# A change to a kernel

A Trainium2 kernel in Tile for eight cores. Each change is traced through the code before it is run; then its result is given, and at the end why.

## The inputs

From the reference program:

~~~python
kernel_name = 'mk_seq_postln_d1_jaxref_r4_ce2c85'
~~~

The reference program's inputs, by name, type and shape, before any split over the cores:

~~~text
L0_attn_x: bfloat16 [1, 4096, 256]
L0_attn_W_in: bfloat16 [1024, 256]
L0_attn_W_conv: bfloat16 [512, 1, 4]
L0_attn_b_conv: bfloat16 [512]
L0_attn_W_dt: bfloat16 [512, 512]
L0_attn_b_dt: bfloat16 [512]
L0_attn_W_B: bfloat16 [16, 512]
L0_attn_W_C: bfloat16 [16, 512]
L0_attn_A_log: bfloat16 [512, 16]
L0_attn_W_out: bfloat16 [256, 512]
L0_ffn_router_weight: bfloat16 [32, 256]
L0_ffn_e_score_bias: bfloat16 [32]
L0_ffn_gate_up_proj: bfloat16 [32, 256, 256]
L0_ffn_down_proj: bfloat16 [32, 256, 128]
L0_ffn_shared_gate_w: bfloat16 [256, 256]
L0_ffn_shared_up_w: bfloat16 [256, 256]
L0_ffn_shared_down_w: bfloat16 [256, 256]
~~~

## The kernel

This version passes the check below.

~~~python
from contextlib import nullcontext
import numpy as np
from concourse import mybir
import concourse.bass as bass
F = mybir.dt.float32
B = mybir.dt.bfloat16
ALU = mybir.AluOpType
AF = mybir.ActivationFunctionType
GROUPS = [list(range(8))]
NJ = 4
ALL = ("core_a", "core_b", "hbm")
def input_shard_spec():
    return {"L0_ffn_gate_up_proj": (ALL, None, None), "L0_ffn_down_proj": (ALL, None, None)}
def _consts():
    k = np.arange(128)
    ident = np.eye(128, dtype=np.float32)
    ysel = np.zeros((128, 4, 32), np.float32)
    for g in range(4):
        ysel[:, g, :] = (8 * g + k[:, None] // 16) == np.arange(32)[None, :]
    mask = np.ones((8, NJ), np.float32)
    mask[0, 0] = 0.0
    return ident, ysel.reshape(128, -1), mask
def _weave(main, sides):
    live = [[g, at, rate, 0.0] for g, at, rate in sides]
    for i, _ in enumerate(main):
        for s in live:
            if i >= s[1] and s[0] is not None:
                s[3] += s[2]
                while s[3] >= 1.0 and s[0] is not None:
                    s[3] -= 1.0
                    if next(s[0], "end") == "end":
                        s[0] = None
    rest = [s[0] for s in live if s[0] is not None]
    while rest:
        rest = [g for g in rest if next(g, "end") != "end"]
class _InOrder:
    def __init__(self, tc, eng):
        self.tc, self.eng, self.on = tc, eng, False
    def __getattr__(self, name):
        fn = getattr(self.eng, name)
        def call(*a, **k):
            r = fn(*a, **k)
            if self.on:
                self.tc.keep_in_program_order(r)
            return r
        return call
def kernel(tc, ins, outs):
    nc = tc.nc
    V, G, S, P = (_InOrder(tc, e) for e in (nc.vector, nc.gpsimd, nc.scalar, nc.tensor))
    Y = nc.sync
    I = {k.replace("L0_", ""): v for k, v in ins.items()}
    x = I["attn_x"]
    out = outs[0]
    ident_c, ysel_c, mask_c = _consts()
    ident_d = nc.inline_tensor(ident_c, name="c_ident")
    ysel_d = nc.inline_tensor(ysel_c, name="c_ysel")
    mask_d = nc.inline_tensor(mask_c, name="c_mask")
    with (
        tc.sbuf_pool(name="w", bufs=1) as wp,
        tc.sbuf_pool(name="st", bufs=2) as st,
        tc.sbuf_pool(name="fr", bufs=1) as fr,
        tc.sbuf_pool(name="sc", bufs=3) as sc,
        tc.sbuf_pool(name="bk", bufs=1) as bk,
        tc.psum_pool(name="py", bufs=1) as py,
        tc.psum_pool(name="pm", bufs=5) as pm,
        tc.psum_pool(name="pa", bufs=2) as pa,
    ):
        wz = wp.tile([128, 128], B, name="wz")
        V.memset(wz[:], 0.0)
        wu = py.tile([128, 128], F, name="wu", tag="yp")
        for _ in range(40):
            P.matmul(wu[:], wz[:], wz[:], start=True, stop=True)
        identf = wp.tile([128, 128], F, name="identf")
        S.dma_start(out=identf[:], in_=ident_d[:])
        win_n = st.tile([128, 4, 256], B, name="win_n", tag="gn", bufs=2)
        wi = I["attn_W_in"][:, :].rearrange("(c p) h -> p c h", p=128)
        S.dma_start(out=win_n[:], in_=wi[:, 0:4])
        warm = wp.tile([128, 1], F, name="warm")
        S.activation(warm[:], wz[:, 0:1], AF.Tanh)
        pid = Y.partition_id()
        xn = wp.tile([128, NJ, 256], B, name="xn")
        x4 = x[0].rearrange("(j r p) h -> r p j h", j=NJ, r=8)
        xsrc = x4[bass.ds(pid, 1)].rearrange("a p j h -> (a p) j h")
        Y.dma_start(out=xn[:, 0:1], in_=xsrc[:, 0:1])
        xh = wp.tile([NJ, 3, 256], B, name="xh")
        xf = x[0]
        xm = xf.rearrange("(m i) h -> m i h", i=128)[:, 125:128, :]
        Y.dma_start(out=xh[1:NJ], in_=xm[bass.ds(pid + 7, 3, 8)])
        Y.dma_start(out=xh[0:1], in_=xf[bass.ds(((pid + 7) % 8) * 128 + 125, 3), :].unsqueeze(0))
        mk = wp.tile([NJ, 1], F, name="mk")
        Y.dma_start(out=mk[:], in_=mask_d[bass.ds(pid, 1), :].rearrange("a p -> p a"))
        Y.dma_start(out=xn[:, 1:NJ], in_=xsrc[:, 1:NJ])
        wconv = wp.tile([128, 4, 4], B, name="wconv")
        S.dma_start(out=wconv[:], in_=I["attn_W_conv"][:, 0, :].rearrange("(b p) k -> p b k", p=128))
        wdt_n = st.tile([128, 4, 512], B, name="wdt_n", tag="gn4", bufs=1)
        S.dma_start(out=wdt_n[:], in_=I["attn_W_dt"][:, :].rearrange("(c p) h -> p c h", p=128))
        brow = wp.tile([1, 2, 512], B, name="brow")
        Y.dma_start(out=brow[:, 0, :], in_=I["attn_b_conv"][:].unsqueeze(0))
        Y.dma_start(out=brow[:, 1, :], in_=I["attn_b_dt"][:].unsqueeze(0))
        wbc_n = st.tile([32, 512], B, name="wbc_n", bufs=1)
        Y.dma_start(out=wbc_n[0:16, :], in_=I["attn_W_B"][:, :])
        Y.dma_start(out=wbc_n[16:32, :], in_=I["attn_W_C"][:, :])
        alog = wp.tile([8, 128], B, name="alog")
        al = I["attn_A_log"][:, :].flatten().rearrange("(b s a q) -> s b a q", b=4, s=8, a=2)
        for a_ in range(2):
            Y.dma_start(out=alog[4 * a_:4 * a_ + 4, :], in_=al[bass.ds(pid, 1), :, a_, :].rearrange("s b q -> (s b) q"))
        winz_n = st.tile([128, 4, 256], B, name="winz_n", tag="gn", bufs=2)
        Y.dma_start(out=winz_n[:], in_=wi[:, 4:8])
        ident = wp.tile([128, 128], B, name="ident")
        V.tensor_copy(ident[:], identf[:])
        ev = [0]
        def evac(dst, src):
            ev[0] += 1
            if ev[0] % 2:
                V.tensor_copy(dst, src)
            else:
                S.copy(dst, src)
        def tbank():
            return pm.tile([128, 8, 128], B, name="tb", tag="mm")
        winT = wp.tile([128, 2, 2, 512], B, name="winT")
        def prep_win(half, src):
            t = tbank()
            for k in range(2):
                for c in range(4):
                    P.transpose(t[:, 4 * k + c, :], src[:, c, 128 * k:128 * k + 128], ident[:])
            t = t[:].rearrange("p (k c) m -> p k c m", k=2)
            o = winT[:, half].rearrange("p k (c m) -> p k c m", c=4)
            S.copy(o[:, :, 0:2], t[:, :, 0:2])
            (S.copy if half else V.tensor_copy)(o[:, :, 2:4], t[:, :, 2:4])
        xT = wp.tile([128, 2, NJ, 131], B, name="xT")
        def prep_x(j0, j1):
            t = tbank()
            for j in range(j0, j1):
                for k in range(2):
                    P.transpose(t[:, 4 * k + j, :], xn[:, j, 128 * k:128 * k + 128], ident[:])
            V.tensor_copy(xT[:, :, j0:j1, 3:131], t[:].rearrange("p (k j) m -> p k j m", k=2)[:, :, j0:j1])
        prep_x(0, 1)
        prep_win(0, win_n)
        def widen(parts):
            t = pm.tile([128, 4, 128], F, name="tw", tag="mm")
            for slot, part in enumerate(parts):
                n = part.shape[0]
                P.matmul(t[:, slot, :], part, ident[0:n, :], start=True, stop=True)
            return t
        V.tensor_scalar(xh[:], xh[:], mk[:], None, ALU.mult)
        for k in range(2):
            t = widen([xh[:, i, 128 * k:128 * k + 128] for i in range(3)])
            evac(xT[:, k, :, 0:3], t[:, 0:3, 0:NJ].rearrange("p i j -> p j i"))
        wcf = wp.tile([128, 4, 4], F, name="wcf")
        V.tensor_copy(wcf[:], wconv[:])
        dg = wp.tile([128, 4, 4, 128], B, name="dg")
        for b in range(4):
            for k in range(4):
                (V if k < 2 else G).tensor_scalar(dg[:, b, k, :], ident[:], wcf[:, b, k:k + 1], None, ALU.mult)
        wdtT = wp.tile([128, 4, 512], B, name="wdtT")
        wbcT = wp.tile([128, 4, 2, 8, 16], B, name="wbcT")
        def prep_front():
            for cc in range(2):
                t = tbank()
                for c2 in range(2):
                    for o in range(4):
                        ci = 2 * cc + c2
                        P.transpose(t[:, 4 * c2 + o, :], wdt_n[:, o, 128 * ci:128 * ci + 128], ident[:])
                evac(wdtT[:, 2 * cc:2 * cc + 2, :].rearrange("p c (o m) -> p (c o) m", o=4), t[:])
            t = widen([wbc_n[:, 128 * c:128 * c + 128] for c in range(4)])
            for i in range(2):
                (V.tensor_copy if i else S.copy)(wbcT[:, :, i], t[:, 0:4, 16 * i:16 * i + 16].unsqueeze(2).to_broadcast([128, 4, 8, 16]))
        V.tensor_scalar(brow[:, 1, :], brow[:, 1, :], 2.0, None, ALU.mult)
        ones1 = wp.tile([1, 128], B, name="ones1")
        V.memset(ones1[:], 1.0)
        mhalf = wp.tile([128, 1], F, name="mhalf")
        V.memset(mhalf[:], -0.5)
        aneg = wp.tile([128, 8], F, name="aneg")
        def prep_late():
            t = widen([alog[:]])
            S.activation(aneg[:], t[:, 0, 0:8], AF.Exp)
            V.tensor_scalar(aneg[:], aneg[:], -1.0, None, ALU.mult)
        last = {"exp": None, "silu": None}
        def after(ins):
            return tc.issue_after(ins) if ins is not None else nullcontext()
        recvs, bcs = [], []
        recv2 = fr.tile([128, 2, 8, 128], F, name="recv2")
        def front(j):
            xi2 = fr.tile([128, 2, 4, 131], B, name="xi2", tag="xi2")
            xi_hi, xi_lo = xi2[:, 0], xi2[:, 1]
            for b2 in range(2):
                ps = pm.tile([128, 2, 256], F, name="xi_ps", tag="mm")
                for b in range(2):
                    bb = 2 * b2 + b
                    for k in range(2):
                        P.matmul(ps[:, b, 0:131], winT[:, 0, k, 128 * bb:128 * bb + 128], xT[:, k, j, :],
                                 start=(k == 0), stop=(k == 1))
                S.copy(xi_hi[:, 2 * b2:2 * b2 + 2, :], ps[:, :, 0:131])
                V.tensor_tensor(xi_lo[:, 2 * b2:2 * b2 + 2, :], ps[:, :, 0:131], xi_hi[:, 2 * b2:2 * b2 + 2, :], ALU.subtract)
            yield
            if j == 0:
                prep_x(1, NJ)
                prep_front()
            ca = pm.tile([128, 4, 128], F, name="ca", tag="mm")
            for b in range(4):
                P.matmul(ca[:, b, :], brow[:, 0, 128 * b:128 * b + 128], ones1[:], start=True, stop=False)
                for q, xi in enumerate((xi_hi, xi_lo)):
                    for k in range(4):
                        P.matmul(ca[:, b, :], dg[:, b, k, :], xi[:, b, k:k + 128], start=False, stop=(q == 1 and k == 3))
            if j == 0:
                for _ in range(30):
                    P.matmul(wu[:], wz[:], wz[:], start=True, stop=True)
            th = fr.tile([128, 4, 128], F, name="th", tag="xi2")
            with after(last["exp"] if j == 1 else None):
                S.activation(th[:], ca[:], AF.Tanh, scale=0.5)
            yield
            u2 = fr.tile([128, 4, 128], F, name="u2")
            V.scalar_tensor_tensor(u2[:], th[:], 1.0, ca[:], ALU.add, ALU.mult)
            uh = fr.tile([128, 4, 128], B, name="uh")
            ul = fr.tile([128, 4, 128], B, name="ul")
            V.tensor_copy(uh[:], u2[:])
            (G if j else V).tensor_tensor(ul[:], u2[:], uh[:], ALU.subtract)
            yield
            dtp = pm.tile([128, 4, 128], F, name="dtp", tag="mm")
            for b in range(4):
                P.matmul(dtp[:, b, :], brow[:, 1, 128 * b:128 * b + 128], ones1[:], start=True, stop=False)
                for q, uu in enumerate((uh, ul)):
                    for c in range(4):
                        P.matmul(dtp[:, b, :], wdtT[:, c, 128 * b:128 * b + 128], uu[:, c, :], start=False, stop=(q == 1 and c == 3))
            pay = fr.tile([128, 2, 4, 128], F, name="pay")
            S.activation(pay[:, 0], dtp[:], AF.Softplus, scale=0.5)
            bcp = pm.tile([128, 2, 128], F, name="bcp", tag="mm")
            for i in range(2):
                for q, uu in enumerate((uh, ul)):
                    for c in range(4):
                        P.matmul(bcp[:, i, :], wbcT[:, c, i].rearrange("p d n -> p (d n)"), uu[:, c, :], start=(q == 0 and c == 0), stop=(q == 1 and c == 3))
            bcm = fr.tile([128, 2, 128], F, name="bcm")
            S.copy(bcm[:], bcp[:])
            yield
            V.scalar_tensor_tensor(pay[:, 1], u2[:], 0.125, pay[:, 0], ALU.mult, ALU.mult)
            if j == 0:
                prep_late()
            made[j] = (pay, bcm)
            yield
        made = {}
        def send(j):
            pay, bcm = made.pop(j)
            recv = recv2[64 * (j % 2):64 * (j % 2) + 64]
            bce = fr.tile([128, 8, 256], F, name="bce", bufs=2)
            with tc.collective(replica_groups=GROUPS, shared_outs=[recv, bce[:]], sems=3, stream="f") as cc:
                s0, s1, s2 = cc.sems
                n0 = cc.remote_dma_broadcast_einops(recv[:, 0], pay[:, 0], remote_sem=s0, rearrange="R (S p) b f -> S (b p) R f")
                n2 = cc.remote_dma_broadcast_einops(recv[:, 1], pay[:, 1], remote_sem=s2, rearrange="R (S p) b f -> S (b p) R f")
                n1 = cc.remote_dma_broadcast_einops(bce[:], bcm[:].rearrange("p i f -> p (i f)"), remote_sem=s1, repeat="R p f -> S p R f")
                cc.wait_inc(s0, n0, acquire=[recv[:, 0]])
                cc.wait_inc(s2, n2, acquire=[recv[:, 1]])
                cc.wait_inc(s1, n1, acquire=[bce[:]])
            recvs.append(recv)
            bcs.append(bce)
            yield
        hl = [wp.tile([128, 8], F, name=f"hl{i}") for i in range(2)]
        yrs = []
        UNITS = [(j, (0, 1)) for j in range(NJ)]
        PIECES = [(u, g, hf) for u, (j, hfs) in enumerate(UNITS) for g in (0, 4, 1, 5, 2, 6, 3, 7) for hf in hfs]
        def load(i):
            u, g, hf = PIECES[i]
            j = UNITS[u][0]
            rr = slice(4 * hf, 4 * hf + 4)
            dw = sc.tile([128, 2, 512], F, name="dw", bufs=8)
            for k in range(2):
                src = recvs[j][8 * g:8 * g + 8, k, rr, :].rearrange("p r f -> p (r f)")
                Y.dma_start(out=dw[:, k, :], in_=src.unsqueeze(1).to_broadcast([8, 16, 512]))
            ac = 4 * (g % 2) + g // 2
            if True:
                last["exp"] = S.activation(dw[:, 0, :], dw[:, 0, :], AF.Exp, scale=aneg[:, ac:ac + 1]).ins
            return dw
        def on_pool(i):
            return i >= 16 and i % 4 == 3
        def mul(i, dw):
            u, g, hf = PIECES[i]
            d1 = dw[:, 1, :].rearrange("p (r f) -> p r f", r=4)
            bc = bcs[UNITS[u][0]][:].rearrange("p r (k f) -> p r k f", k=2)
            (G if on_pool(i) else V).tensor_tensor(d1, d1, bc[:, 4 * hf:4 * hf + 4, 0, :], ALU.mult)
        ysel = wp.tile([128, 4, 32], F, name="ysel")
        Y.dma_start(out=ysel[:], in_=ysel_d[:, :].rearrange("p (a m) -> p a m", m=32))
        def scan():
            n = len(PIECES)
            ahead = [load(i) for i in range(5)]
            for i in range(4):
                if i < 2 or on_pool(i):
                    mul(i, ahead[i])
            hcs, due = [], []
            for i, (u, g, hf) in enumerate(PIECES):
                j, hfs = UNITS[u]
                nt = 64 * len(hfs)
                rr = slice(4 * hf, 4 * hf + 4)
                if i + 5 < n:
                    ahead.append(load(i + 5))
                if i + 4 < n and on_pool(i + 4):
                    mul(i + 4, ahead[i + 4])
                if i + 2 < n and not on_pool(i + 2):
                    mul(i + 2, ahead[i + 2])
                dw = ahead[i]
                if g == 0 and hf == hfs[0]:
                    yp = py.tile([128, 512], F, name="yp", tag="yp")
                    ysb = sc.tile([64, 8, nt], F, name="ysb", tag="ysb", bufs=1)
                if hf == hfs[0]:
                    init = hl[(u + 1) % 2][:, g:g + 1] if u else 0.0
                h = sc.tile([128, 512], F, name="h", bufs=3)
                V.tensor_tensor_scan(h[:], dw[:, 0, :], dw[:, 1, :], init, ALU.mult, ALU.add)
                init = h[:, 511:512]
                bc = bcs[j][:].rearrange("p r (k f) -> p r k f", k=2)
                hC = sc.tile([128, 512], F, name="hC", bufs=5)
                G.tensor_tensor(hC[:].rearrange("p (r f) -> p r f", r=4), h[:].rearrange("p (r f) -> p r f", r=4), bc[:, rr, 1, :], ALU.mult)
                if hf == hfs[-1] and u < len(UNITS) - 1:
                    G.tensor_copy(hl[u % 2][:, g:g + 1], h[:, 511:512])
                hcs.append((g, hf, hC))
                if len(hcs) == 4:
                    for g_, hf_, hC_ in hcs:
                        r0 = 64 * hf_ + 32 * (g_ // 4)
                        P.matmul(yp[r0:r0 + 32, :], ysel[:, g_ % 4, :], hC_[:], start=(g_ % 4 == 0), stop=(g_ % 4 == 3))
                    hcs = []
                if due and i == due[0][0]:
                    due.pop(0)[1]()
                if g == 7 and hf == hfs[-1]:
                    ends = unit_end(u, yp, ysb)
                    due += [(i + 1, ends[0]), (i + 2, ends[1])]
                yield
            for _, fn in due:
                fn()
        def unit_end(u, yp, ysb):
            def copy():
                S.copy(ysb[:, 0:4, :], yp[0:64, :].rearrange("p (r f) -> p r f", r=4))
                S.copy(ysb[:, 4:8, :], yp[64:128, :].rearrange("p (r f) -> p r f", r=4))
            def send():
                yr = bk.tile([128, 4, 128], F, name="yr", tag="yr", bufs=1)
                with tc.collective(replica_groups=GROUPS, shared_outs=[yr[:]], sems=1, stream="y") as cc:
                    (s0,) = cc.sems
                    n0 = cc.remote_dma_broadcast_einops(yr[:], ysb[:], remote_sem=s0, rearrange="R (b p) S f -> S (R p) b f", sizes={"p": 16})
                    cc.wait_inc(s0, n0, acquire=[yr[:]])
                yrs.append(yr)
            return copy, send
        wall = [wp.tile([128, 8, 768], B, name=f"wall{e}") for e in range(4)]
        wsh = wp.tile([128, 2, 768], B, name="wsh")
        woutT = wp.tile([128, 4, 256], B, name="woutT")
        rT = wp.tile([128, 2, 128], B, name="rT")
        ebias = wp.tile([128, 32], F, name="ebias")
        def prep_moe():
            gn = st.tile([128, 4, 2, 256], B, name="gn", tag="gn4", bufs=1)
            Y.dma_start(out=gn[:], in_=I["ffn_gate_up_proj"][:, :, :].rearrange("e (c p) h -> p e c h", p=128))
            dn = st.tile([128, 4, 2, 128], B, name="dn", tag="gn", bufs=2)
            Y.dma_start(out=dn[:], in_=I["ffn_down_proj"][:, :, :].rearrange("e (c p) i -> p e c i", p=128))
            prep_win(1, winz_n)
            wout_n = st.tile([128, 2, 512], B, name="wout_n", tag="gn", bufs=2)
            Y.dma_start(out=wout_n[:], in_=I["attn_W_out"][:, :].rearrange("(c p) h -> p c h", p=128))
            rt_n = st.tile([32, 256], B, name="rt_n", bufs=1)
            Y.dma_start(out=rt_n[:], in_=I["ffn_router_weight"][:, :])
            ebias_b = st.tile([128, 32], B, name="ebias_b", bufs=1)
            Y.dma_start(out=ebias_b[:], in_=I["ffn_e_score_bias"][:].partition_broadcast(128))
            sd_n = st.tile([128, 2, 256], B, name="sd_n", tag="wbc_n", bufs=1)
            Y.dma_start(out=sd_n[:], in_=I["ffn_shared_down_w"][:, :].rearrange("(c p) h -> p c h", p=128))
            own = st.tile([128, 4, 768], B, name="own", bufs=1)
            yield
            def own_copy(e):
                t = tbank()
                for c in range(2):
                    for k in range(2):
                        P.transpose(t[:, 2 * c + k, :], gn[:, e, c, 128 * k:128 * k + 128], ident[:])
                    P.transpose(t[:, 4 + c, :], dn[:, e, c, :], ident[:])
                S.copy(own[:, e, :], t[:, 0:6, :].rearrange("p q m -> p (q m)"))
            def own_send(e):
                with tc.collective(replica_groups=GROUPS, shared_outs=[wall[e][:]], sems=1, stream="w") as cc:
                    (s0,) = cc.sems
                    n0 = cc.remote_dma_broadcast_einops(wall[e][:], own[:, e, :], remote_sem=s0, repeat="R p f -> S p R f")
                    cc.wait_inc(s0, n0, acquire=[wall[e][:]])
            own_copy(0)
            yield
            own_copy(1)
            own_send(0)
            yield
            own_copy(2)
            yield
            own_copy(3)
            sg_n = st.tile([128, 2, 2, 256], B, name="sg_n", tag="gn4", bufs=1)
            Y.dma_start(out=sg_n[:, 0], in_=I["ffn_shared_gate_w"][:, :].rearrange("(c p) h -> p c h", p=128))
            Y.dma_start(out=sg_n[:, 1], in_=I["ffn_shared_up_w"][:, :].rearrange("(c p) h -> p c h", p=128))
            yield
            t = tbank()
            for b in range(4):
                for c in range(2):
                    P.transpose(t[:, 2 * b + c, :], wout_n[:, c, 128 * b:128 * b + 128], ident[:])
            S.copy(woutT[:].rearrange("p b (c m) -> p (b c) m", c=2), t[:])
            t = widen([rt_n[:, 128 * k:128 * k + 128] for k in range(2)])
            S.copy(rT[:], t[:, 0:2, :])
            V.tensor_copy(ebias[:], ebias_b[:])
            yield
            own_send(1)
            yield
            t = tbank()
            for i in range(2):
                for c in range(2):
                    for k in range(2):
                        P.transpose(t[:, 4 * i + 2 * c + k, :], sg_n[:, c, i, 128 * k:128 * k + 128], ident[:])
            S.copy(wsh[:, :, 0:512], t[:].rearrange("p (e q) m -> p e (q m)", e=2))
            t = tbank()
            for i in range(2):
                for c in range(2):
                    P.transpose(t[:, 2 * i + c, :], sd_n[:, c, 128 * i:128 * i + 128], ident[:])
            S.copy(wsh[:, :, 512:768], t[:, 0:4, :].rearrange("p (e q) m -> p e (q m)", e=2))
            yield
            yield
            own_send(2)
            yield
            yield
            own_send(3)
            yield
        def ln_stats(r, nt):
            stt = bk.tile([nt, 6], F, name="bst", tag="bst")
            V.bn_stats(stt[:], r[:])
            mv = bk.tile([nt, 2], F, name="bmv", tag="bmv")
            V.bn_aggr(mv[:], stt[:])
            ve = bk.tile([nt, 1], F, name="ve", tag="ve")
            V.tensor_scalar(ve[:], mv[:, 1:2], 1e-5, None, ALU.add)
            rs = bk.tile([nt, 1], F, name="rs", tag="rs")
            G.tensor_tensor(rs[:], ve[:], mhalf[0:nt], ALU.pow)
            return mv, rs
        def ln_apply(r, st_, o):
            mv, rs = st_
            V.tensor_scalar(o[:], r[:], mv[:, 0:1], rs[:], ALU.subtract, ALU.mult)
        def back_z(u):
            j, hfs = UNITS[u]
            nt = 64 * len(hfs)
            xTu = xT[:, :, j, 3:131]
            zp = pm.tile([128, 4, nt], F, name="zp", tag="mm")
            for b in range(4):
                for k in range(2):
                    P.matmul(zp[:, b, :], winT[:, 1, k, 128 * b:128 * b + 128], xTu[:, k], start=(k == 0), stop=(k == 1))
            tz = bk.tile([128, 4, nt], F, name="tz", tag="tz", bufs=1)
            S.activation(tz[:], zp[:], AF.Tanh, scale=0.5)
            yield
            sz = st.tile([128, 4, nt], F, name="sz", tag="gn", bufs=2)
            V.scalar_tensor_tensor(sz[:], tz[:], 1.0, zp[:], ALU.add, ALU.mult)
            szs[u] = sz
            yield
        szs = {}
        def back(u):
            j, hfs = UNITS[u]
            nt = 64 * len(hfs)
            xnu = xn[:, j, :]
            final = u == len(UNITS) - 1
            yr, sz = yrs[u], szs[u]
            g2 = bk.tile([128, 4, nt], F, name="g2", tag="tz", bufs=1)
            V.tensor_tensor(g2[:], yr[:], sz[:], ALU.mult)
            gh = bk.tile([128, 4, nt], B, name="gh", tag="gh")
            gl = bk.tile([128, 4, nt], B, name="gl", tag="gl")
            S.copy(gh[:], g2[:])
            yield
            V.tensor_tensor(gl[:], g2[:], gh[:], ALU.subtract)
            op = pa.tile([nt, 256], F, name="op", tag="acc")
            n = 0
            for gg in (gh, gl):
                for b in range(4):
                    P.matmul(op[:], gg[:, b, :], woutT[:, b, :], start=(n == 0), stop=(n == 7))
                    n += 1
            yield
            r = bk.tile([nt, 256], F, name="r", tag="r", bufs=2)
            V.scalar_tensor_tensor(r[:], op[:], 0.5, xnu, ALU.mult, ALU.add)
            ln1 = ln_stats(r, nt)
            yield
            yield
            x1 = bk.tile([nt, 256], F, name="x1", tag="x1", bufs=2)
            ln_apply(r, ln1, x1)
            xtp = pm.tile([128, 2, nt], F, name="xtp", tag="mm")
            for k in range(2):
                P.transpose(xtp[:, k, :], x1[:, 128 * k:128 * k + 128], identf[0:nt, 0:nt])
            xth = bk.tile([128, 2, nt], B, name="xth", tag="xth", bufs=2)
            xtl = bk.tile([128, 2, nt], B, name="xtl", tag="xtl", bufs=2)
            yield
            S.copy(xth[:], xtp[:])
            yield
            V.tensor_tensor(xtl[:], xtp[:], xth[:], ALU.subtract)
            lgw = pm.tile([nt, 128], F, name="lg", tag="mm")
            lg = lgw[:, 0:32]
            n = 0
            for xx in (xth, xtl):
                for k in range(2):
                    P.matmul(lgw[:], xx[:, k, :], rT[:, k, :], start=(n == 0), stop=(n == 3))
                    n += 1
            yield
            ORDER = (0, 1, 2, 3, 4, 5, 6, 7, 8)
            live = {}
            def stage_a(i):
                q = ORDER[i]
                ne = 4 if q < 8 else 2
                W = wall[q // 2][:, 4 * (q % 2):4 * (q % 2) + 4] if q < 8 else wsh
                gp = pm.tile([128, 4, nt], F, name="gp", tag="mm")
                up = pm.tile([128, 4, nt], F, name="up", tag="mm")
                for c, pt in enumerate((gp, up)):
                    for e in range(ne):
                        for k in range(2):
                            o_ = 256 * c + 128 * k
                            P.matmul(pt[:, e, :], W[:, e, o_:o_ + 128], xth[:, k, :], start=(k == 0), stop=(k == 1))
                if final and i >= 3:
                    tu = sc.tile([128, 2, 4, nt], B, name="tul", tag="hC" if i < 8 else "h", bufs=5 if i < 8 else 3)
                else:
                    tu = bk.tile([128, 3, 4, nt], B, name="tu", bufs=3)
                S.activation(tu[:, 0, 0:ne], gp[:, 0:ne], AF.Silu if final else AF.Copy)
                if not final:
                    S.activation(tu[:, 2, 0:ne], gp[:, 0:ne], AF.Tanh, scale=0.5)
                    S.activation(tu[:, 1, 0:ne], up[:, 0:ne], AF.Copy, scale=0.5)
                elif final and i > 3 and i % 2:
                    V.tensor_copy(tu[:, 1, 0:ne], up[:, 0:ne])
                else:
                    S.copy(tu[:, 1, 0:ne], up[:, 0:ne])
                live[i] = (q, ne, W, tu)
            def stage_w(i):
                q, ne, W, tu = live[i]
                if q < 8:
                    (G if i % 4 else V).tensor_tensor(tu[:, 1], tu[:, 1], wbc[:, q], ALU.mult)
            def stage_m(i):
                q, ne, W, tu = live[i]
                V.tensor_tensor(tu[:, 0, 0:ne], tu[:, 0, 0:ne], tu[:, 1, 0:ne], ALU.mult)
                if not final:
                    V.tensor_tensor(tu[:, 2, 0:ne], tu[:, 2, 0:ne], tu[:, 0, 0:ne], ALU.mult)
            def stage_c(i):
                q, ne, W, tu = live.pop(i)
                halves = (0,) if final else (0, 2)
                for v in halves:
                    for e in range(ne):
                        P.matmul(acc[:], tu[:, v, e, :], W[:, e, 512:768], start=(i == 0 and v == 0 and e == 0),
                                 stop=(i == 8 and v == halves[-1] and e == ne - 1))
            def small(name, w=1):
                return bk.tile([nt, w], F, name=name, tag=name, bufs=2)
            mx = small("mx")
            V.reduce_max(mx[:], lg, axis=mybir.AxisListType.X)
            nmx = small("nmx")
            V.tensor_scalar(nmx[:], mx[:], -1.0, None, ALU.mult)
            pe_ = small("pe_", 32)
            sm = small("sm")
            S.activation(pe_[:], lg, AF.Exp, bias=nmx[:], accum_out=sm[:])
            stage_a(0)
            yield
            rc = small("rc")
            V.reciprocal(rc[:], sm[:])
            co = small("co", 32)
            V.scalar_tensor_tensor(co[:], pe_[:], rc[:], ebias[0:nt, :], ALU.mult, ALU.add)
            t8 = small("t8", 8)
            V.max(t8[:], co[:])
            ws = small("ws", 32)
            wsum = small("wsum")
            V.scalar_tensor_tensor(ws[:], co[:], t8[:, 5:6], pe_[:], ALU.is_ge, ALU.mult, accum_out=wsum[:])
            V.tensor_scalar(wsum[:], wsum[:], rc[:], 1e-12, ALU.mult, ALU.max)
            rw = small("rw")
            V.reciprocal(rw[:], wsum[:])
            wb = bk.tile([nt, 32], B, name="wb", tag="wb")
            V.tensor_scalar(wb[:], ws[:], rw[:], rc[:], ALU.mult, ALU.mult)
            stage_a(1)
            if final:
                stage_a(2)
                stage_a(3)
            yield
            wtp = pm.tile([32, nt], B, name="wtp", tag="mm")
            P.transpose(wtp[:], wb[:], ident[0:nt, 0:nt])
            wt = bk.tile([32, nt], B, name="wt", tag="wt")
            S.copy(wt[:], wtp[:])
            wbc = st.tile([128, 8, 4, 128], B, name="wbc", tag="own", bufs=1)
            def spread(q):
                wps = pm.tile([128, 4, nt], F, name="wps", tag="mm")
                for r_ in range(4):
                    ex = 4 * (4 * (q % 2) + r_) + q // 2
                    P.matmul(wps[:, r_, :], ident[0:32, ex:ex + 1].to_broadcast([32, 128]), wt[:], start=True, stop=True)
                return wps
            if not final:
                stage_a(2)
            yield
            acc = pa.tile([nt, 256], F, name="acc", tag="acc")
            if final:
                for i in range(4, 9):
                    stage_a(i)
                    yield
                for i in range(9):
                    stage_m(i)
                    q, ne, W, tu = live[i]
                    if q < 8:
                        wps = spread(q)
                        V.tensor_tensor(tu[:, 0], tu[:, 0], wps[:], ALU.mult)
                    stage_c(i)
                    yield
            else:
                for q in range(8):
                    S.copy(wbc[:, q], spread(q)[:])
                    if q in (2, 4):
                        stage_w(q // 2 - 1)
                    if q % 2:
                        yield
                for i in range(9):
                    stage_m(i)
                    stage_c(i)
                    if i + 3 < 9:
                        stage_a(i + 3)
                    if i + 2 < 9:
                        stage_w(i + 2)
                    yield
            r2 = bk.tile([nt, 256], F, name="r2", tag="r", bufs=2)
            V.tensor_tensor(r2[:], acc[:], x1[:], ALU.add)
            ln2 = ln_stats(r2, nt)
            yield
            yield
            o = bk.tile([nt, 256], B, name="o", tag="o")
            ln_apply(r2, ln2, o)
            yield
            og = st.tile([nt, 8, 256], B, name="og", tag="gn4", bufs=1)
            with tc.collective(replica_groups=GROUPS, shared_outs=[og[:]], sems=1, stream="o") as cc:
                (s0,) = cc.sems
                n0 = cc.remote_dma_broadcast_einops(og[:], o[:], remote_sem=s0, repeat="R p f -> S p R f")
                cc.wait_inc(s0, n0, acquire=[og[:]])
            t0 = 1024 * j + 512 * hfs[0]
            Y.dma_start(out=out[0, t0:t0 + 8 * nt, :].rearrange("(r p) h -> p r h", r=8), in_=og[:])
            yield
        for _ in front(0):
            pass
        for _ in send(0):
            pass
        sides = [(front(1), 0, 1.0), (send(1), 6, 1.0), (prep_moe(), 2, 0.6)]
        for j in range(2, NJ):
            sides += [(front(j), 16 * (j - 2) + 9, 0.7), (send(j), 16 * (j - 1), 1.0)]
        sides += [(back_z(u), 16 * u + 10, 0.5) for u in range(NJ)]
        sides += [(back(u), 16 * (u + 1) + 3, 1.0) for u in range(NJ - 1)]
        sides.append((back(NJ - 1), 64, 1.0))
        _weave(scan(), sides)
~~~

## The check

Each version is built for the chip and then run in the instruction-level simulator with its race detector on. The run must end, and the outputs must be finite and agree with the reference within bounds. A version can fail by a data race, a semaphore race, a deadlock, NaN or inf, wrong values, a read of memory that it has not written, or a refusal by the build. The simulator fills memory that was never written with NaN and refuses most reads of bytes that still belong to an earlier tile. Tile gives a tile its slot at its first write; tiles of one tag take their slots in the order in which the code first writes them, while other ready work may be reordered; a deadlock over slots is found when the kernel is built.

## Change 1, to the kernel above

~~~diff
--- before.py
+++ after.py
@@ -1,4 +1,5 @@
 from contextlib import nullcontext
+import ml_dtypes
 import numpy as np
 from concourse import mybir
 import concourse.bass as bass
@@ -17,9 +18,12 @@
     ysel = np.zeros((128, 4, 32), np.float32)
     for g in range(4):
         ysel[:, g, :] = (8 * g + k[:, None] // 16) == np.arange(32)[None, :]
+    sel = np.zeros((128, 8, 128), np.float32)
+    for g in range(8):
+        sel[:, g, :] = (k[:, None] % 64) == (8 * g + k[None, :] // 16)
     mask = np.ones((8, NJ), np.float32)
     mask[0, 0] = 0.0
-    return ident, ysel.reshape(128, -1), mask
+    return ident, ysel.reshape(128, -1), sel.reshape(128, -1).astype(ml_dtypes.bfloat16), mask
 def _weave(main, sides):
     live = [[g, at, rate, 0.0] for g, at, rate in sides]
     for i, _ in enumerate(main):
@@ -51,9 +55,10 @@
     I = {k.replace("L0_", ""): v for k, v in ins.items()}
     x = I["attn_x"]
     out = outs[0]
-    ident_c, ysel_c, mask_c = _consts()
+    ident_c, ysel_c, sel_c, mask_c = _consts()
     ident_d = nc.inline_tensor(ident_c, name="c_ident")
     ysel_d = nc.inline_tensor(ysel_c, name="c_ysel")
+    sel_d = nc.inline_tensor(sel_c, name="c_sel")
     mask_d = nc.inline_tensor(mask_c, name="c_mask")
     with (
         tc.sbuf_pool(name="w", bufs=1) as wp,
@@ -62,8 +67,9 @@
         tc.sbuf_pool(name="sc", bufs=3) as sc,
         tc.sbuf_pool(name="bk", bufs=1) as bk,
         tc.psum_pool(name="py", bufs=1) as py,
-        tc.psum_pool(name="pm", bufs=5) as pm,
-        tc.psum_pool(name="pa", bufs=2) as pa,
+        tc.psum_pool(name="pd", bufs=2) as pd,
+        tc.psum_pool(name="pm", bufs=4) as pm,
+        tc.psum_pool(name="pa", bufs=1) as pa,
     ):
         wz = wp.tile([128, 128], B, name="wz")
         V.memset(wz[:], 0.0)
@@ -104,6 +110,8 @@
         al = I["attn_A_log"][:, :].flatten().rearrange("(b s a q) -> s b a q", b=4, s=8, a=2)
         for a_ in range(2):
             Y.dma_start(out=alog[4 * a_:4 * a_ + 4, :], in_=al[bass.ds(pid, 1), :, a_, :].rearrange("s b q -> (s b) q"))
+        sel = wp.tile([128, 8, 128], B, name="sel")
+        Y.dma_start(out=sel[:], in_=sel_d[:, :].rearrange("p (g m) -> p g m", g=8))
         winz_n = st.tile([128, 4, 256], B, name="winz_n", tag="gn", bufs=2)
         Y.dma_start(out=winz_n[:], in_=wi[:, 4:8])
         ident = wp.tile([128, 128], B, name="ident")
@@ -179,7 +187,6 @@
         def after(ins):
             return tc.issue_after(ins) if ins is not None else nullcontext()
         recvs, bcs = [], []
-        recv2 = fr.tile([128, 2, 8, 128], F, name="recv2")
         def front(j):
             xi2 = fr.tile([128, 2, 4, 131], B, name="xi2", tag="xi2")
             xi_hi, xi_lo = xi2[:, 0], xi2[:, 1]
@@ -223,7 +230,9 @@
                     for c in range(4):
                         P.matmul(dtp[:, b, :], wdtT[:, c, 128 * b:128 * b + 128], uu[:, c, :], start=False, stop=(q == 1 and c == 3))
             pay = fr.tile([128, 2, 4, 128], F, name="pay")
+            pays = fr.tile([128, 2, 2, 4, 128], B, name="pays")
             S.activation(pay[:, 0], dtp[:], AF.Softplus, scale=0.5)
+            S.copy(pays[:, 0, 0], pay[:, 0])
             bcp = pm.tile([128, 2, 128], F, name="bcp", tag="mm")
             for i in range(2):
                 for q, uu in enumerate((uh, ul)):
@@ -233,22 +242,29 @@
             S.copy(bcm[:], bcp[:])
             yield
             V.scalar_tensor_tensor(pay[:, 1], u2[:], 0.125, pay[:, 0], ALU.mult, ALU.mult)
+            (G if j else V).tensor_tensor(pays[:, 1, 0], pay[:, 0], pays[:, 0, 0], ALU.subtract)
+            yield
+            V.tensor_copy(pays[:, 0, 1], pay[:, 1])
+            (G if j else V).tensor_tensor(pays[:, 1, 1], pay[:, 1], pays[:, 0, 1], ALU.subtract)
+            made[j] = (pays, bcm)
             if j == 0:
                 prep_late()
-            made[j] = (pay, bcm)
             yield
         made = {}
         def send(j):
-            pay, bcm = made.pop(j)
-            recv = recv2[64 * (j % 2):64 * (j % 2) + 64]
+            pays, bcm = made.pop(j)
+            recv = fr.tile([128, 2, 8, 128], B, name="recv", bufs=2)
             bce = fr.tile([128, 8, 256], F, name="bce", bufs=2)
-            with tc.collective(replica_groups=GROUPS, shared_outs=[recv, bce[:]], sems=3, stream="f") as cc:
+            with tc.collective(replica_groups=GROUPS, shared_outs=[recv[:], bce[:]], sems=3, stream="f") as cc:
                 s0, s1, s2 = cc.sems
-                n0 = cc.remote_dma_broadcast_einops(recv[:, 0], pay[:, 0], remote_sem=s0, rearrange="R (S p) b f -> S (b p) R f")
-                n2 = cc.remote_dma_broadcast_einops(recv[:, 1], pay[:, 1], remote_sem=s2, rearrange="R (S p) b f -> S (b p) R f")
+                n = [0, 0]
+                for k in range(2):
+                    for q in range(2):
+                        n[k] += cc.remote_dma_broadcast_einops(recv[64 * q:64 * q + 64, k], pays[:, q, k], remote_sem=(s0, s2)[k],
+                                                               rearrange="R (S p) b f -> S (b p) R f")
                 n1 = cc.remote_dma_broadcast_einops(bce[:], bcm[:].rearrange("p i f -> p (i f)"), remote_sem=s1, repeat="R p f -> S p R f")
-                cc.wait_inc(s0, n0, acquire=[recv[:, 0]])
-                cc.wait_inc(s2, n2, acquire=[recv[:, 1]])
+                cc.wait_inc(s0, n[0], acquire=[recv[:, 0]])
+                cc.wait_inc(s2, n[1], acquire=[recv[:, 1]])
                 cc.wait_inc(s1, n1, acquire=[bce[:]])
             recvs.append(recv)
             bcs.append(bce)
@@ -257,33 +273,34 @@
         yrs = []
         UNITS = [(j, (0, 1)) for j in range(NJ)]
         PIECES = [(u, g, hf) for u, (j, hfs) in enumerate(UNITS) for g in (0, 4, 1, 5, 2, 6, 3, 7) for hf in hfs]
+        def spread_rows(i, k):
+            u, g, hf = PIECES[i]
+            ps = pd.tile([128, 512], F, name="sp")
+            P.matmul(ps[:], sel[:, g, :], recvs[UNITS[u][0]][:, k, 4 * hf:4 * hf + 4, :].rearrange("p r f -> p (r f)"), start=True, stop=True)
+            return ps
         def load(i):
+            g = PIECES[i][1]
+            ps = spread_rows(i, 0)
+            dA = sc.tile([128, 512], F, name="dA", bufs=7)
+            ac = 4 * (g % 2) + g // 2
+            last["exp"] = S.activation(dA[:], ps[:], AF.Exp, scale=aneg[:, ac:ac + 1]).ins
+            return dA
+        def mul(i):
             u, g, hf = PIECES[i]
-            j = UNITS[u][0]
-            rr = slice(4 * hf, 4 * hf + 4)
-            dw = sc.tile([128, 2, 512], F, name="dw", bufs=8)
-            for k in range(2):
-                src = recvs[j][8 * g:8 * g + 8, k, rr, :].rearrange("p r f -> p (r f)")
-                Y.dma_start(out=dw[:, k, :], in_=src.unsqueeze(1).to_broadcast([8, 16, 512]))
-            ac = 4 * (g % 2) + g // 2
-            if True:
-                last["exp"] = S.activation(dw[:, 0, :], dw[:, 0, :], AF.Exp, scale=aneg[:, ac:ac + 1]).ins
-            return dw
-        def on_pool(i):
-            return i >= 16 and i % 4 == 3
-        def mul(i, dw):
-            u, g, hf = PIECES[i]
-            d1 = dw[:, 1, :].rearrange("p (r f) -> p r f", r=4)
+            ps = spread_rows(i, 1)
+            dB = sc.tile([128, 512], F, name="dB", bufs=4)
             bc = bcs[UNITS[u][0]][:].rearrange("p r (k f) -> p r k f", k=2)
-            (G if on_pool(i) else V).tensor_tensor(d1, d1, bc[:, 4 * hf:4 * hf + 4, 0, :], ALU.mult)
+            V.tensor_tensor(dB[:].rearrange("p (r f) -> p r f", r=4), ps[:].rearrange("p (r f) -> p r f", r=4), bc[:, 4 * hf:4 * hf + 4, 0, :], ALU.mult)
+            return dB
         ysel = wp.tile([128, 4, 32], F, name="ysel")
         Y.dma_start(out=ysel[:], in_=ysel_d[:, :].rearrange("p (a m) -> p a m", m=32))
         def scan():
             n = len(PIECES)
-            ahead = [load(i) for i in range(5)]
-            for i in range(4):
-                if i < 2 or on_pool(i):
-                    mul(i, ahead[i])
+            ahead, dbs = [], []
+            for i in range(5):
+                ahead.append(load(i))
+                if i < 2:
+                    dbs.append(mul(i))
             hcs, due = [], []
             for i, (u, g, hf) in enumerate(PIECES):
                 j, hfs = UNITS[u]
@@ -291,18 +308,15 @@
                 rr = slice(4 * hf, 4 * hf + 4)
                 if i + 5 < n:
                     ahead.append(load(i + 5))
-                if i + 4 < n and on_pool(i + 4):
-                    mul(i + 4, ahead[i + 4])
-                if i + 2 < n and not on_pool(i + 2):
-                    mul(i + 2, ahead[i + 2])
-                dw = ahead[i]
+                if i + 2 < n:
+                    dbs.append(mul(i + 2))
                 if g == 0 and hf == hfs[0]:
                     yp = py.tile([128, 512], F, name="yp", tag="yp")
                     ysb = sc.tile([64, 8, nt], F, name="ysb", tag="ysb", bufs=1)
                 if hf == hfs[0]:
                     init = hl[(u + 1) % 2][:, g:g + 1] if u else 0.0
                 h = sc.tile([128, 512], F, name="h", bufs=3)
-                V.tensor_tensor_scan(h[:], dw[:, 0, :], dw[:, 1, :], init, ALU.mult, ALU.add)
+                V.tensor_tensor_scan(h[:], ahead[i][:], dbs[i][:], init, ALU.mult, ALU.add)
                 init = h[:, 511:512]
                 bc = bcs[j][:].rearrange("p r (k f) -> p r k f", k=2)
                 hC = sc.tile([128, 512], F, name="hC", bufs=5)
@@ -616,10 +630,9 @@
             pass
         for _ in send(0):
             pass
-        sides = [(front(1), 0, 1.0), (send(1), 6, 1.0), (prep_moe(), 2, 0.6)]
-        for j in range(2, NJ):
-            sides += [(front(j), 16 * (j - 2) + 9, 0.7), (send(j), 16 * (j - 1), 1.0)]
+        sides = [(front(1), 0, 1.0), (send(1), 7, 1.0), (prep_moe(), 2, 1.0)]
+        sides += [(front(2), 9, 1.0), (send(2), 16, 1.0), (front(3), 17, 1.0), (send(3), 32, 1.0)]
         sides += [(back_z(u), 16 * u + 10, 0.5) for u in range(NJ)]
-        sides += [(back(u), 16 * (u + 1) + 3, 1.0) for u in range(NJ - 1)]
+        sides += [(back(u), 16 * (u + 1) + 4, 1.4) for u in range(NJ - 1)]
         sides.append((back(NJ - 1), 64, 1.0))
         _weave(scan(), sides)
~~~

### Trace

1. Inventory, in diff order.
 - `_consts` gains `sel` [128, 8×128] in bf16, reaching SBUF through `sel_d` and a Y-queue load.
 - PSUM pools change: `pd` bufs=2 is new, `pm` goes 5→4, `pa` goes 2→1, `py` stays at 1.
 - `recv2` is removed.
 - `front` gains bf16 `pays` [128,2,2,4,128] and one more yield. `made[j]` now holds `(pays, bcm)`.
 - `send` allocates `recv` [128,2,8,128] bf16, bufs=2, with two broadcasts on each of s0 and s2.
 - `load`/`mul` replace the `dw` DMAs with a matmul into `sp`, then `dA` (7 slots) and `dB` (4 slots). `on_pool` goes away.
 - The side schedule changes: `prep_moe` 0.6→1.0, front(2) and front(3) 0.7→1.0, front(3) moves from 25 to 17 and send(1) from 6 to 7, and `back(u)` goes from +3 at 1.0 to +4 at 1.4.

2. Does the selection matmul rebuild the right rows? `sel[:, g, :]` has `(k % 64) == 8g + m//16`, so output partition m sums recv rows 8g+m//16 and 64+8g+m//16. `pays[:, 0, k]` (high part) goes to partitions 0..63 and `pays[:, 1, k]` (rest) to 64..127. The sum is high plus remainder for the row that the old DMA repeated 16 times. Both operands are bf16, K=128, N=4×128=512 and the output is fp32, exactly one 2 KiB bank, which the Trainium skill's PSUM page gives as the limit for one matmul. `start=True, stop=True` makes each a complete group.

3. Are the new operands legal? `mul` on V reads one PSUM input (`ps`) and one SBUF input (`bc`); G never touches `sp`. The G subtracts in `front` read `pay` and `pays`, both SBUF. Banks: 1+2+4+1 = 8, all of PSUM. SBUF: removed `dw` 8×4 KiB and `recv2` 8 KiB, 40 KiB in all; added `dA` 14, `dB` 8, `recv` 8, `pays` 4, `sel` 2, 36 KiB in all. Space shrinks.

4. Do the semaphore counts hold? `n[k] +=` sums the two broadcasts of one k, and `cc.wait_inc(s0, n[0], ...)` waits for the full sum, so neither half's arrival alone meets it. The source [128,4,128] through "R (S p) b f -> S (b p) R f" gives 64 partitions × 8 × 128, the shape of `recv[64q:64q+64, k]`.

5. Are `made[j]` and `recvs[j]` ready when used? `front` now has six yields and sets `made` in segment 6. front(1) runs at i=0..5, send(1) at 7, and `load(16)` is called in body 11. front(2) runs at 9..14, send(2) at 16, `load(32)` in body 27. front(3) runs at 17..22, send(3) at 32, `load(48)` in body 43. Slot reuse: recv(2) takes recv(0)'s slot; the last read of recv(0), `mul(15)`, is in body 13, and the last use of bce(0) is in body 15. `pays` of front(2) is first written at i=12, after send(1). All are in order.

6. `sp` slots: in a body, `load(i+5)` writes one, Exp drains it to `dA`, `mul(i+2)` writes the other and V drains it to `dB`. At most 6 of 7 `dA` and 3 of 4 `dB` are live, so neither drain depends on something later.

7. Does `pa` with one slot hold both `op` and `acc`, each `tag="acc"`? Segments of a non-final `back`: 1 g2/gh, 2 `op`, 3 `r`, 4 empty, 5 `x1`/`xtp`, 6 xth, 7 lg, 8–10 stage_a(0..2), 11–14 the spread loop, 15–23 the nine stage_c trips, 24 `r2`, 25 empty, 26 `o`, 27 send. Within one `back`, `op` is read by `r` in segment 3 and `acc` is first written in segment 15. That closes inside one unit.

8. Across units 0 and 1: back(0) starts at i=20, back(1) at 36. After i=37 back(0) has had 18 steps, 25.2, so segment 24 has run. back(1) has had 2 steps, 2.8, so segment 2 runs at i=37, and back(0) stands earlier in `sides`. Thus `r2` of unit 0, the last reader of its `acc`, is written just ahead of unit 1's `op`. Units 1 and 2 have the same offset of 16. These overlaps close.

9. Across units 2 and 3: back(2) starts at 52. Scan yields 64 times, so back(2) gets i=52..63, 12 steps, 16.8, and has run 16 segments; its `acc` was first written in segment 15. back(3) starts at 64, so it never runs in the main loop and goes to `rest`, where each round advances back(2) and then back(3) by one. Round 2: segments 18 and 2. Round 3: 19 and 3. Round 8: 24 and 8. In code order, then, back(3)'s `op` (round 2) and `r` (round 3) precede back(2)'s `r2` (round 8).

10. Can the scheduler simply let back(2) go ahead? `op` of unit 3 waits for the only `acc` slot, held by unit 2 until `V.tensor_tensor(r2[:], acc[:], x1[:], ALU.add)`. Other ready work may move past, and the stage_a tiles do not interfere: the last, stage_a(8), is in segment 20, round 4, before unit 3's `xtp` in round 5. But `r2` is itself a tile: `bk.tile([nt, 256], F, name="r2", tag="r", bufs=2)`, the same tag as `r = bk.tile(..., tag="r", bufs=2)`. Tiles of one tag are first written in code order, so unit 2's `r2` cannot be first written before unit 3's `r`.

11. Following it round: `r`(3) reads `op`(3); `op`(3) needs the slot of `acc`(2); that slot is released only after the write of `r2`(2) has read it; `r2`(2) must follow `r`(3) in tag `r`. The cycle is closed. Two slots in tag `r` do not break it, since the order of first writes, not the count, binds. With `pa` at 2, `op`(3) took the other slot and `r`(3) did not depend on `r2`(2), so the old version had no such cycle.

12. Remaining places. `prep_moe` at rate 1.0 runs its early segments from i=2; `prep_win(1, ...)` is in its first, ahead of back_z(0) at 10. `own` is read by its last send well before `wbc` (same tag) is written about i=27. With `pm` at 4, `gp` and `up` are drained in the same stage, and `ca`, `zp` and `xtp` wait on nothing later.

13. Weighing: the arithmetic, counts, operand legality and front-end order close. The `acc`/`r` cycle at the tail follows from static code order, so it holds on every schedule that keeps the tag order, and a slot deadlock is found when the kernel is built, before any run. The forecast is a deadlock between unit 2's `r2` and unit 3's `op`.

Verdict before the run: it deadlocks (chance of passing: 8 in 100).

### Result

The version deadlocked.

~~~text
concourse.bass_interp.DeadlockException: Deadlock detected!
Tile op_3085 (needed by I-3086, InstMatmult from kernel.py::46) is waiting for a slot of tag 'acc' of pool 'pa' (bufs=1); all of that tag's slots are held by acc_2859.
If the tiles on a line above must be live at the same time, raise bufs= for their tag or give some of them another tag.
Core 0, ins I-3087, InstMatmult from kernel.py::46 deadlocked waiting for instruction I-3086, InstMatmult from kernel.py::46 to start in instruction I-3087
Core 0, ins I-3088, InstMatmult from kernel.py::46 deadlocked waiting for instruction I-3087, InstMatmult from kernel.py::46 to start in instruction I-3088
Core 0, ins I-3132, InstBNStatsAggregate from kernel.py::46 deadlocked waiting for instruction I-3130, InstBNStats from /opt
~~~

## Trying a fix

Steps 9 to 11 found this fault: op_3085, needed by I-3086, is unit 3's `op`, and acc_2859 is unit 2's, in the one slot of 'acc' in `pa`. A repair must free `op` from that slot. Splitting tag `r` leaves the same order in `bst`, `bmv`, `ve` and `rs`.

~~~diff
--- before.py
+++ after.py
@@ -466,5 +466,5 @@
             yield
             V.tensor_tensor(gl[:], g2[:], gh[:], ALU.subtract)
-            op = pa.tile([nt, 256], F, name="op", tag="acc")
+            op = pm.tile([nt, 256], F, name="op", tag="mm")
             n = 0
             for gg in (gh, gl):
~~~

Unit 3's `op` now needs only an `mm` slot, whose earlier holders drain without `r2` of unit 2, so `r` can be written and `r2` follows. `pa` holds only `acc`, and unit 3's comes after unit 2's `r2`. The banks stay at 1+2+4+1 = 8. The risk is order in `mm`: unit 2's later `gp` and `up` wait for unit 3's `op`, hence for `yr`, which needs nothing from them. A fault hidden in the new front end remains possible. Chance of passing: 83 in 100.

The patched version passed the check.

The pass confirms that moving `op` to tag `mm` removes the deadlock, and that no other fault stops this version in the simulator; the patched version was not run on a chip. The patch cures the fault and keeps the whole change, `pa` at one slot included. It gives up some freedom of order: unit 2's `gp` and `up` of rounds 3 and 4 now follow unit 3's `op` in `mm`. The text before the run said that a repair must free `op` from the slot; that is too strict. By the code, a tag of its own for `r2` would break the cycle too: unit 2's `r2` could then be written and release `acc`, and the tiles of `bst`, `bmv`, `ve` and `rs` are first written only after `r2` has read `acc`, so their order does not hold the slot. That repair was not run.

## Why change 1 failed

Tiles of one tag are first written in code order, and a waiting tile gets its slot only after the holder's last reader. The first rule comes from the statement of the check; the slot message shows only that `op` waits for the slot that acc_2859 holds. The message names only tag `acc`, so units 2 and 3 and the edge through tag `r` are read from the code. Before the change `pa` had two slots, so unit 3's `op` could use the one that unit 2's `acc` did not hold.

On a chip. The build stops while the instructions are being ordered, so no program exists and nothing reaches a chip.

The trace in hindsight. The deciding steps are 9 to 11, and they hold: the `rest` interleaving, then the cycle. Recounted: 12 × 1.4 = 16.8, so 16 segments; 16 + 2 = 18 and 16 + 8 = 24; 18 × 1.4 = 25.2 for back(0) through i=37; `wbc` at i=27 (8 × 1.4 = 11.2); banks 1+2+4+1 = 8; SBUF 40 KiB removed against 36 KiB added. The message settles the tag, pool and holder; the `r` link stays an inference from the code. The pass of the patched version bears out, for the simulator only, what steps 2 to 6 closed: the selection matmul, operand legality, semaphore counts and slot reuse.

To carry over. When a tag shared by two roles drops to one slot, walk the generators' tail in code order as well as the steady state, and check whether the holder's last use waits, through data or through the order of first writes in another tag, for anything that needs the waiting tile.
